# Sharing the per-state scaling of the transposed delta-u blocks between the Scalar engine and GpSimd, with the main loop of the Scalar engine rearranged to match

A Trainium2 kernel in raw Bass, reviewed for correctness before it was run.

## The reference

~~~python
import numpy as np
import jax
import jax.numpy as jnp
def _softmax(x, axis=-1):
    return jax.nn.softmax(x, axis=axis)
def _gelu(x):
    return jax.nn.gelu(x, approximate=True)
def _silu(x):
    return jax.nn.silu(x)
def _sigmoid(x):
    return jax.nn.sigmoid(x)
def _layernorm(x, axis=-1, eps=1e-05):
    m = jnp.mean(x, axis=axis, keepdims=True)
    v = jnp.var(x, axis=axis, keepdims=True)
    return (x - m) / jnp.sqrt(v + eps)
def _scatter_add(tgt, idx, src, axis=0):
    return tgt.at[idx].add(src)
def _segment_sum(src, seg, n):
    return jax.ops.segment_sum(src, seg, n)
kernel_name = 'mk_adaln_d1_jaxref_r8_a5ae19'
def setup_inputs(seed: int=0):
    np.random.seed(seed)
    _w = jnp.asarray
    def _L0_attn_setup():
        import jax, jax.numpy as jnp
        import numpy as np
        B, L, D = (4, 128, 128)
        DI, DS, DC, DR = (256, 16, 4, 64)
        def _mamba(x, in_proj, conv_w, conv_b, x_proj, dt_w, dt_b, A_log, Dsk, out_proj):
            xz = x @ in_proj.T
            xh, z = jnp.split(xz, 2, axis=-1)
            xp = jnp.pad(xh, ((0, 0), (DC - 1, 0), (0, 0)))
            Ls = xh.shape[1]
            xc = conv_b + sum((xp[:, k:k + Ls, :] * conv_w[:, k] for k in range(DC)))
            xc = jax.nn.silu(xc)
            dbc = xc @ x_proj.T
            dt, Bm, Cm = jnp.split(dbc, [DR, DR + DS], axis=-1)
            delta = jax.nn.softplus(dt @ dt_w.T + dt_b)
            A = -jnp.exp(A_log)
            def step(h, inp):
                u_t, d_t, B_t, C_t = inp
                h = h * jnp.exp(d_t[:, :, None] * A) + (d_t * u_t)[:, :, None] * B_t[:, None, :]
                return (h, jnp.einsum('bds,bs->bd', h, C_t))
            inps = (jnp.moveaxis(xc, 1, 0), jnp.moveaxis(delta, 1, 0), jnp.moveaxis(Bm, 1, 0), jnp.moveaxis(Cm, 1, 0))
            h0 = jnp.zeros((x.shape[0], DI, DS), x.dtype)
            _, ys = jax.lax.scan(step, h0, inps)
            y = jnp.moveaxis(ys, 0, 1) + xc * Dsk
            y = y * jax.nn.silu(z)
            return y @ out_proj.T
        key = jax.random.key(seed)
        ks = jax.random.split(key, 24)
        rn = lambda k, shape, s=0.02: s * jax.random.normal(k, shape, jnp.float32)
        inp = {'x': jax.random.normal(ks[0], (B, L, D), jnp.float32)}
        for i, p in enumerate(('f', 'b')):
            o = 1 + i * 8
            inp[f'in_proj_{p}'] = rn(ks[o], (2 * DI, D))
            inp[f'conv_w_{p}'] = rn(ks[o + 1], (DI, DC), 0.2)
            inp[f'conv_b_{p}'] = rn(ks[o + 2], (DI,), 0.1)
            inp[f'x_proj_{p}'] = rn(ks[o + 3], (DR + 2 * DS, DI))
            inp[f'dt_w_{p}'] = rn(ks[o + 4], (DI, DR), 0.1)
            inp[f'dt_b_{p}'] = rn(ks[o + 5], (DI,), 0.5)
            inp[f'A_log_{p}'] = jnp.log(jnp.broadcast_to(jnp.arange(1.0, DS + 1.0, dtype=jnp.float32), (DI, DS))) + 0.0
            inp[f'D_{p}'] = jnp.ones((DI,), jnp.float32)
            inp[f'out_proj_{p}'] = rn(ks[o + 6], (D, DI))
        inp['ln_w'] = jnp.ones((D,), jnp.float32)
        inp['ln_b'] = jnp.zeros((D,), jnp.float32)
        return inp
    _L0_attn_in = _L0_attn_setup()
    def _L0_ffn_setup():
        import jax, jax.numpy as jnp
        import numpy as np
        B, S, H, E, K, F = (4, 256, 128, 8, 64, 512)
        key = jax.random.key(seed)
        k0, k1, k2, k3 = jax.random.split(key, 4)
        sc = lambda d: 1.0 / np.sqrt(d).astype(np.float32)
        return {'x': jax.random.normal(k0, (B, S, H), jnp.float32), 'Wg': jax.random.normal(k1, (E, H), jnp.float32) * sc(H), 'W1': jax.random.normal(k2, (E, H, F), jnp.float32) * sc(H), 'b1': jnp.zeros((E, F), jnp.float32), 'W2': jax.random.normal(k3, (E, F, H), jnp.float32) * sc(F), 'b2': jnp.zeros((E, H), jnp.float32)}
    _L0_ffn_in = _L0_ffn_setup()
    _L0_c = _w((lambda *s: np.random.randn(*s).astype(np.float32) * 0.05)(2, 128))
    _L0_wmod = _w((lambda *s: np.random.randn(*s).astype(np.float32) * 0.05)(128, 6 * 128) * 128 ** (-0.5))
    _d = {'L0_attn_x': _L0_attn_in['x'], 'L0_attn_in_proj_f': _L0_attn_in['in_proj_f'], 'L0_attn_conv_w_f': _L0_attn_in['conv_w_f'], 'L0_attn_conv_b_f': _L0_attn_in['conv_b_f'], 'L0_attn_x_proj_f': _L0_attn_in['x_proj_f'], 'L0_attn_dt_w_f': _L0_attn_in['dt_w_f'], 'L0_attn_dt_b_f': _L0_attn_in['dt_b_f'], 'L0_attn_A_log_f': _L0_attn_in['A_log_f'], 'L0_attn_D_f': _L0_attn_in['D_f'], 'L0_attn_out_proj_f': _L0_attn_in['out_proj_f'], 'L0_attn_in_proj_b': _L0_attn_in['in_proj_b'], 'L0_attn_conv_w_b': _L0_attn_in['conv_w_b'], 'L0_attn_conv_b_b': _L0_attn_in['conv_b_b'], 'L0_attn_x_proj_b': _L0_attn_in['x_proj_b'], 'L0_attn_dt_w_b': _L0_attn_in['dt_w_b'], 'L0_attn_dt_b_b': _L0_attn_in['dt_b_b'], 'L0_attn_A_log_b': _L0_attn_in['A_log_b'], 'L0_attn_D_b': _L0_attn_in['D_b'], 'L0_attn_out_proj_b': _L0_attn_in['out_proj_b'], 'L0_attn_ln_w': _L0_attn_in['ln_w'], 'L0_attn_ln_b': _L0_attn_in['ln_b'], 'L0_ffn_Wg': _L0_ffn_in['Wg'], 'L0_ffn_W1': _L0_ffn_in['W1'], 'L0_ffn_b1': _L0_ffn_in['b1'], 'L0_ffn_W2': _L0_ffn_in['W2'], 'L0_ffn_b2': _L0_ffn_in['b2'], 'L0_c': _L0_c, 'L0_wmod': _L0_wmod}
    _x0 = _d['L0_attn_x']
    _d['L0_attn_x'] = jax.random.normal(jax.random.fold_in(jax.random.key(seed), 1), (2, 1024, 128), dtype=_x0.dtype)
    del _x0
    return _d
def reference(L0_attn_x, L0_attn_in_proj_f, L0_attn_conv_w_f, L0_attn_conv_b_f, L0_attn_x_proj_f, L0_attn_dt_w_f, L0_attn_dt_b_f, L0_attn_A_log_f, L0_attn_D_f, L0_attn_out_proj_f, L0_attn_in_proj_b, L0_attn_conv_w_b, L0_attn_conv_b_b, L0_attn_x_proj_b, L0_attn_dt_w_b, L0_attn_dt_b_b, L0_attn_A_log_b, L0_attn_D_b, L0_attn_out_proj_b, L0_attn_ln_w, L0_attn_ln_b, L0_ffn_Wg, L0_ffn_W1, L0_ffn_b1, L0_ffn_W2, L0_ffn_b2, L0_c, L0_wmod):
    def _L0_attn_ref(x, in_proj_f, conv_w_f, conv_b_f, x_proj_f, dt_w_f, dt_b_f, A_log_f, D_f, out_proj_f, in_proj_b, conv_w_b, conv_b_b, x_proj_b, dt_w_b, dt_b_b, A_log_b, D_b, out_proj_b, ln_w, ln_b):
        import jax, jax.numpy as jnp
        import numpy as np
        B, L, D = (4, 128, 128)
        DI, DS, DC, DR = (256, 16, 4, 64)
        def _mamba(x, in_proj, conv_w, conv_b, x_proj, dt_w, dt_b, A_log, Dsk, out_proj):
            xz = x @ in_proj.T
            xh, z = jnp.split(xz, 2, axis=-1)
            xp = jnp.pad(xh, ((0, 0), (DC - 1, 0), (0, 0)))
            Ls = xh.shape[1]
            xc = conv_b + sum((xp[:, k:k + Ls, :] * conv_w[:, k] for k in range(DC)))
            xc = jax.nn.silu(xc)
            dbc = xc @ x_proj.T
            dt, Bm, Cm = jnp.split(dbc, [DR, DR + DS], axis=-1)
            delta = jax.nn.softplus(dt @ dt_w.T + dt_b)
            A = -jnp.exp(A_log)
            def step(h, inp):
                u_t, d_t, B_t, C_t = inp
                h = h * jnp.exp(d_t[:, :, None] * A) + (d_t * u_t)[:, :, None] * B_t[:, None, :]
                return (h, jnp.einsum('bds,bs->bd', h, C_t))
            inps = (jnp.moveaxis(xc, 1, 0), jnp.moveaxis(delta, 1, 0), jnp.moveaxis(Bm, 1, 0), jnp.moveaxis(Cm, 1, 0))
            h0 = jnp.zeros((x.shape[0], DI, DS), x.dtype)
            _, ys = jax.lax.scan(step, h0, inps)
            y = jnp.moveaxis(ys, 0, 1) + xc * Dsk
            y = y * jax.nn.silu(z)
            return y @ out_proj.T
        yf = _mamba(x, in_proj_f, conv_w_f, conv_b_f, x_proj_f, dt_w_f, dt_b_f, A_log_f, D_f, out_proj_f)
        yb = jnp.flip(_mamba(jnp.flip(x, 1), in_proj_b, conv_w_b, conv_b_b, x_proj_b, dt_w_b, dt_b_b, A_log_b, D_b, out_proj_b), 1)
        h = x + yf + yb
        mu = jnp.mean(h, axis=-1, keepdims=True)
        var = jnp.mean(jnp.square(h - mu), axis=-1, keepdims=True)
        return (h - mu) / jnp.sqrt(var + 1e-05) * ln_w + ln_b
    def _L0_ffn_ref(x, Wg, W1, b1, W2, b2):
        import jax, jax.numpy as jnp
        import numpy as np
        B, S, H, E, K, F = (4, 256, 128, 8, 64, 512)
        b, s, h = x.shape
        logits = jnp.einsum('bsh,eh->bse', x, Wg)
        Sm = jnp.swapaxes(jax.nn.softmax(logits, axis=-1), 1, 2)
        G, I = jax.lax.top_k(Sm, K)
        ex = jnp.take_along_axis(x[:, None, :, :], I[..., None], axis=2)
        h1 = jax.nn.gelu(jnp.einsum('bekh,ehf->bekf', ex, W1) + b1[None, :, None, :])
        out = jnp.einsum('bekf,efh->bekh', h1, W2) + b2[None, :, None, :]
        out = G[..., None] * out
        new_x = jnp.zeros_like(x).at[jnp.arange(b)[:, None, None], I].add(out)
        return new_x
    x = L0_attn_x
    mod = (_silu(L0_c) @ L0_wmod).reshape(L0_c.shape[0], 6, 1, -1)
    sa, ca, ga, sb, cb, gb = (mod[:, 0], mod[:, 1], mod[:, 2], mod[:, 3], mod[:, 4], mod[:, 5])
    ga = (2 * (ga >= 0) - 1) * jnp.maximum(jnp.abs(ga), 0.25)
    gb = (2 * (gb >= 0) - 1) * jnp.maximum(jnp.abs(gb), 0.25)
    h = _layernorm(x, axis=-1) * (1 + ca) + sa
    x = x + ga * _L0_attn_ref(h, L0_attn_in_proj_f, L0_attn_conv_w_f, L0_attn_conv_b_f, L0_attn_x_proj_f, L0_attn_dt_w_f, L0_attn_dt_b_f, L0_attn_A_log_f, L0_attn_D_f, L0_attn_out_proj_f, L0_attn_in_proj_b, L0_attn_conv_w_b, L0_attn_conv_b_b, L0_attn_x_proj_b, L0_attn_dt_w_b, L0_attn_dt_b_b, L0_attn_A_log_b, L0_attn_D_b, L0_attn_out_proj_b, L0_attn_ln_w, L0_attn_ln_b)
    h = _layernorm(x, axis=-1) * (1 + cb) + sb
    x = x + gb * _L0_ffn_ref(h, L0_ffn_Wg, L0_ffn_W1, L0_ffn_b1, L0_ffn_W2, L0_ffn_b2)
    return x
_drawn_inputs = setup_inputs
def setup_inputs(seed=0):
    import zlib
    import numpy as np
    out = dict(_drawn_inputs(seed))
    spreads = {'L0_attn_D_f': (1.0, 0.6),
     'L0_attn_D_b': (1.0, 0.6),
     'L0_attn_ln_w': (1.0, 0.2),
     'L0_attn_ln_b': (0.0, 0.3),
     'L0_ffn_b1': (0.0, 0.8),
     'L0_ffn_b2': (0.0, 0.8)}
    factors = {'L0_attn_in_proj_f': 8.0,
     'L0_attn_conv_w_f': 8.0,
     'L0_attn_conv_b_f': 8.0,
     'L0_attn_x_proj_f': 8.0,
     'L0_attn_dt_w_f': 8.0,
     'L0_attn_dt_b_f': 8.0,
     'L0_attn_A_log_f': 8.0,
     'L0_attn_out_proj_f': 8.0,
     'L0_attn_in_proj_b': 8.0,
     'L0_attn_conv_w_b': 8.0,
     'L0_attn_conv_b_b': 8.0,
     'L0_attn_x_proj_b': 8.0,
     'L0_attn_dt_w_b': 8.0,
     'L0_attn_dt_b_b': 8.0,
     'L0_attn_A_log_b': 8.0,
     'L0_attn_out_proj_b': 8.0}
    for name, (base, spread) in spreads.items():
        noise = np.random.default_rng([zlib.crc32(name.encode()), seed]).standard_normal(out[name].shape)
        drawn = base * np.exp(spread * noise) if base else spread * noise
        out[name] = jnp.asarray(drawn.astype(out[name].dtype))
    for name, factor in factors.items():
        out[name] = (out[name] * factor).astype(out[name].dtype)
    return out
~~~

## The kernel before

This version passed the check below.

Parts that the change does not touch are left out, as marked.

~~~python
import numpy as np
import concourse.bass as bass
from concourse import mybir
from contextlib import ExitStack
NB, L, D = 2, 1024, 128
DI, DS, DC, DR = 256, 16, 4, 64
E, TOPK, F = 8, 64, 512
P = 128
NH = DI // P
NBLK = L // P
CH = 512
NCH = L // CH
BPC = CH // P
XD = DR + 2 * DS
NU = 2 * NB
NG = NU * DS
NT = NG * NH
PAD = DC - 1
FC = F // P
NPAIR = E // 2
EPS = 1e-5
NBIAS = 2 * NH
WPARTS = [("a_log", 2 * NH * DS), ("dskip", 2 * NH),
          ("in_x", 2 * DI), ("in_z", 2 * DI), ("xproj", 2 * NH * XD), ("outproj", 2 * NH * D),
          ("wg", E), ("b1", E * FC), ("b2", E), ("bias", 2 * NBIAS), ("convc", 2 * NH * DC)]
WAT, WCOLS = {}, 0
# ... lines 27 to 29 left out
NX = 3
XLO = [L * c // NX for c in range(NX + 1)]
FIRST_ITEMS = ([("B", 0), ("B", 1), ("BT", 0)]
               + [("DT", j) for j in range(4)] + [("DU", j) for j in range(4)])
LAST_ITEMS = [("YT", j) for j in range(4)] + [("O", j) for j in range(2)]
NORM_ITEMS = [("LT", 0), ("LT", 1), ("LG", 0), ("ST", 0), ("ST", 1), ("PT", 0)]
NORM_AT = {8: 0, 9: 1, 11: 2, 12: 3, 13: 4, 14: 5, 15: 6, 30: 7}
POW_AT = (9, 15)
NORM_ITEM_AT = {("LT", 0): 0, ("LT", 1): 1, ("LG", 0): 3, ("ST", 0): 7, ("ST", 1): 8, ("PT", 0): 31}
SOFTMAX_AT, CHOOSE_AT, SLOTS_AT = 6, 10, 28
CHOOSE_STEPS = [t for t in range(CHOOSE_AT, SLOTS_AT) if t % 9 != 0]
assert len(CHOOSE_STEPS) == 2 * (TOPK // 8)
DU_AT = 25
def schedule():
    parts = [[] for _ in range(NT)]
    for u in range(NU):
        items = []
        if u + 1 < NU:
            nxt = u + 1
            items += [("X", 0, nxt), ("X", 1, nxt)]
            items += [(k, j, u - 1) for k, j in LAST_ITEMS] if u > 0 else [("Z", j, u) for j in range(4)]
            items += [("X", j, nxt) for j in range(2, NH * NX)]
            items += [("Z", 0, nxt), ("B", 0, nxt), ("Z", 1, nxt), ("B", 1, nxt), ("Z", 2, nxt), ("BT", 0, nxt)]
            items += [("DT", j, nxt) for j in range(4)] + [("Z", 3, nxt)]
        at = NH * DS * u
        for it in items:
            parts[at] += [(it, 0), (it, 1)]
            at += 1
        assert at <= NH * DS * u + DU_AT
        if u + 1 < NU:
            for j in range(4):
                parts[NH * DS * u + DU_AT + j] += [(("DU", j, u + 1), 0), (("DU", j, u + 1), 1)]
            at = NH * DS * u + DU_AT + 4
        assert at <= NH * DS * (u + 1) - 2
    at = NH * DS * (NU - 1)
    for (k, j), t in NORM_ITEM_AT.items():
        parts[at + t] += [((k, j, 0), 0), ((k, j, 0), 1)]
    for k, j in LAST_ITEMS:
        t = min(t for t in range(3, NH * DS) if not parts[at + t])
        parts[at + t] += [((k, j, NU - 2), 0), ((k, j, NU - 2), 1)]
    ends = [[it for it, p in row if p == 1] for row in parts]
    return parts, [row[0] if row else None for row in ends]
PARTS, ENDS = schedule()
SP_AT = 22
GATES_AT, ADD_LN_AT = 9, (11, 13)
ORDER = [(k, j, 0) for k, j in FIRST_ITEMS]
ORDER += [it for it in ENDS if it is not None]
NLAST = len(ORDER)
ORDER += [(k, j, NU - 1) for k, j in LAST_ITEMS] + [(k, j, 1) for k, j in NORM_ITEMS]
NUMBER = {it: n for n, it in enumerate(ORDER)}
NFIRST = len(FIRST_ITEMS)
BY_ACT = ("B", "DT", "DU", "YT", "LT")
BY_DVE = ("X", "Z", "BT", "O", "LG", "ST", "PT")
def count_of(it, kinds):
    return sum(o[0] in kinds for o in ORDER[:NUMBER[it] + 1])
def product_at(e):
    u, t = divmod(e, DS * NH)
    if u + 1 == NU or t not in (SP_AT + 1, SP_AT + 2):
        return None
    return t - SP_AT - 1
def build_block(nc, x_d, mod_d, wpack_d, bcast_d, dtw_d, w1_d, w2_d, crow_d, out_d):
    fp32 = mybir.dt.float32
    ALU = mybir.AluOpType
    ACT = mybir.ActivationFunctionType
    AX = mybir.AxisListType
    ctx = ExitStack()
    with ctx:
        def sb(name, shape):
            return ctx.enter_context(nc.sbuf_tensor(name, shape, fp32))
        def pb(name, shape):
            return ctx.enter_context(nc.psum_tensor(name, shape, fp32))
        def sem(name):
            return ctx.enter_context(nc.semaphore(name))
# ... lines 103 to 106 left out
        lnv = sb("lnv", [P, 2, D])
        dtw = sb("dtw", [DR, 2, DI])
        area1 = sb("area1", [P, 2, 2, NH, L])
        xc = [area1[:, p, 0] for p in range(2)]
        delta = [area1[:, p, 1] for p in range(2)]
        area2 = sb("area2", [P, 2, 2, NBLK, DI])
        duT = [area2[:, p, 0] for p in range(2)]
        gz = [area2[:, p, 1] for p in range(2)]
        bT = sb("bT", [P, 2, NBLK, DS])
        pre = sb("pre", [P, NH, L])
        xdbl = sb("xdbl", [XD, L])
        th = sb("th", [P, CH])
        dA = sb("dA", [P, 3, L])
        dBuT = sb("dBuT", [P, 2, NBLK, DI])
        hc = sb("hc", [P, 3, L])
        area3 = sb("area3", [P, 6 + NH, L])
# ... lines 123 to 125 left out
        du = yg
        area4 = sb("area4", [P, 2 * DC * DI])
        Aneg = sb("Aneg", [P, 2, NH, DS])
        dskip = sb("dskip", [P, 2, NH, P])
# ... lines 130 to 143 left out
        def bank(it):
            n = NUMBER[it]
            if n >= NLAST:
                return [pro, dBu[1]][(n - NLAST) % 2]
            if n < NFIRST:
                return [pro, yT[:, 0, 0:BPC], yT[:, 0, BPC:NBLK], yT[:, 1, 0:BPC], yT[:, 1, BPC:NBLK]][n % 5]
            return pro
        def flat(b):
            return b[:, :] if len(b.shape) == 2 else b.rearrange("p n t -> p (n t)")
        def x_count(n, u):
            return n if u == 0 else NH + NH * NX * (u - 1) + n
        def wait_x(eng, half, c, u):
            if u == 0:
# ... lines 157 to 159 left out
        def x_part(it):
            c, half = divmod(it[1], NH)
            return half, XLO[c], XLO[c + 1]
        s_x = sem("x_loaded")
        s_w = sem("weights_loaded")
# ... lines 165 to 174 left out
        modt_ready = sem("modt_ready")
        xn_ready = sem("xn_ready")
        xn_turned = sem("xn_turned")
        ht_ready = sem("ht_ready")
        xh_ready = sem("first_projection_ready")
        acc0_ready = sem("first_tap_ready")
        taps_ready = sem("first_taps_ready")
        th0_ready = sem("first_tanh_ready")
        x_ready = sem("x_ready")
        xacc_ready = sem("x_last_tap_ready")
        thx_ready = sem("x_tanh_ready")
        scaled_ready = sem("scaled_bias_ready")
        others_ready = sem("other_weights_ready")
        gab_kept = sem("gab_kept")
        pro_ready = sem("pro_ready")
        item_act = sem("item_act")
        item_dve = sem("item_dve")
        tanh_ready = sem("tanh_ready")
        delta_ready = sem("delta_ready")
        du_ready = sem("du_ready")
        c_stored = sem("c_stored")
        cb_ready = [sem(f"cb_ready{i}") for i in range(3)]
        da_ready = sem("da_ready")
        dbut_ready = sem("dbut_ready")
        dbu_ready = sem("dbu_ready")
        scan_done = sem("scan_done")
        hc_done = sem("hc_done")
        yacc_done = sem("yacc_done")
        gate_done = sem("gate_done")
        act_step = sem("act_step")
        dve_step = sem("dve_step")
        var_ready = sem("var_ready")
        rstd_ready = sem("rstd_ready")
        lnx_ready = sem("lnx_ready")
        exp_ready = sem("exp_ready")
        sm_ready = sem("sm_ready")
        ones_ready = sem("ones_ready")
        pos_ready = sem("pos_ready")
        onehot_ready = sem("onehot_ready")
        gathered = sem("gathered")
        ext_ready = sem("ext_ready")
        slogits_ready = sem("slogits_ready")
        slots_shifted = sem("slots_shifted")
        slots_exp = sem("slots_exp")
        eot_ready = sem("eot_ready")
        eo_turned = sem("eo_turned")
        gcol_ready = sem("gcol_ready")
        up_ready = sem("up_ready")
        gelu_ready = sem("gelu_ready")
        turned = sem("onehot_turned")
        kept_act = sem("onehot_kept_act")
        kept_dve = sem("onehot_kept_dve")
        down_ready = sem("down_ready")
        eo_ready = sem("eo_ready")
        scattered = sem("scattered")
        x2_ready = sem("x2_ready")
        s_w1 = sem("w1_loaded")
        s_w2 = sem("w2_loaded")
        s_out = sem("out_stored")
        def w(name, n=None):
            return wp[:, WAT[name]:WAT[name] + (dict(WPARTS)[name] if n is None else n)]
        def down_bank(q):
            return dBu[0] if q % 2 == 0 else dBu[2]
        def up_bank(q):
            return flat(yT[:, 0, q % 2 * BPC:(q % 2 + 1) * BPC])
        def dtb(dr, half):
            at = WAT["bias"] + NBIAS + dr * NH + half
            return wp[:, at:at + 1]
        def unit(u):
            return u // 2, u % 2, u % 2
        def wait_item(eng, *it):
            if it[0] in BY_ACT:
                eng.wait_ge(item_act, count_of(it, BY_ACT))
            else:
                eng.wait_ge(item_dve, count_of(it, BY_DVE))
        def chunks(u):
            return range(NCH) if u % 2 == 0 else range(NCH - 1, -1, -1)
        def wait_delta(eng, half, u):
            if u == 0:
                wait_item(eng, "DT", half * NCH + NCH - 1, 0)
            else:
                eng.wait_ge(delta_ready, NH * (u - 1) + half + 1)
        def xh(half):
            return yT[:, half].rearrange("p n t -> p (n t)")
        inx = w("in_x").rearrange("p (d c) -> p d c", d=2)
        wz = w("in_z").rearrange("p (d c) -> p d c", d=2)
        xproj = w("xproj").rearrange("p (d h c) -> p d h c", d=2, h=NH)
        outproj = w("outproj").rearrange("p (d h c) -> p d h c", d=2, h=NH)
        gtemp = acc[:, 1, 0:3 * NB, :].rearrange("p n d -> p (n d)").rearrange("p (i s) -> p i s", i=3)
        convc = w("convc").rearrange("p (d h k) -> p d h k", d=2, h=NH)
# ... lines 265 to 273 left out
        onehotT = area2[:, :, :, :, :].rearrange("p a b c d -> p (a b c d)").rearrange(
            "p (b q n t) -> p b q n t", b=NB, q=NPAIR, n=NBLK)
        w1s = dBuT[:, :, :, :].rearrange("p a b c -> p (a b c)").rearrange("p (e f) -> p e f", e=E)
        w2a = area4[:, :].rearrange("p (e c h) -> p e c h", e=4, c=FC)
        thx = area4[:, 0:2 * CH].rearrange("p (i n) -> p i n", i=2)
# ... lines 279 to 305 left out
        def _(sp):
# ... lines 307 to 315 left out
            load_x(1)
            for g in range(NG):
                u, s = divmod(g, DS)
                if s == 0:
                    wait_item(sp, "B", 1, u)
                    sp.dma_start(crow_d[u], xdbl[DR + DS:XD, :]).then_inc(c_stored, 16)
                    sp.wait_ge(c_stored, 16 * (u + 1))
                if g >= 3:
                    sp.wait_ge(hc_done, NH * (g - 2))
                if g == NG - DS // 2:
                    sp.wait_ge(x_ready, x_count(NH * NX, NU - 1))
                    sp.wait_ge(var_ready, 2)
# ... lines 328 to 330 left out
                sp.dma_start(Cb[:, g % 3, :], crow_d[u, s:s + 1, :].partition_broadcast(P)).then_inc(cb_ready[g % 3], 16)
            sp.wait_ge(dbu_ready, NCH * NT)
            sp.dma_start(w1s, w1_d.rearrange("e h f -> h e f")).then_inc(s_w1, 16)
            for b in range(NB):
                for c in range(NCH):
                    ns = slice(c * BPC, (c + 1) * BPC)
                    sp.wait_ge(x2_ready, NCH * b + c + 1)
                    sp.dma_start(out_d[b].rearrange("(n p) d -> p n d", p=P)[:, ns, :], x[:, b, ns, :]).then_inc(s_out, 16)
            sp.wait_ge(s_out, 16 * NB * NCH)
        @block.gpsimd
        def _(g_):
            g_.memset(ident[:, :], 0.0).then_inc(s_c, 1)
            g_.memset(ones[:, :], 1.0).then_inc(s_c, 1)
            g_.memset(mhalf[:, :], -0.5).then_inc(s_c, 1)
            g_.memset(hT[:, :, :], 0.0).then_inc(s_c, 1)
            g_.memset(emask[:, :, :], 0.0).then_inc(s_c, 1)
            g_.iota(iotak[:, :], [[1, TOPK]], base=1, channel_multiplier=0,
                    allow_small_or_imprecise_dtypes=True).then_inc(s_c, 1)
            g_.wait_ge(s_c, 6)
            g_.affine_select(out=ident[:, :], in_=ident[:, :], compare_op=ALU.not_equal, fill=1.0, base=0,
                             pattern=[[-1, P]], channel_multiplier=1).then_inc(s_c, 1)
            g_.wait_ge(s_c, 7)
            g_.affine_select(out=emask[0:64, :, :], in_=emask[0:64, :, :], compare_op=ALU.not_equal, fill=1.0,
                             base=0, pattern=[[-2, NPAIR], [1, E]], channel_multiplier=0).then_inc(s_c, 1)
            g_.wait_ge(s_c, 8)
            g_.affine_select(out=emask[64:P, :, :], in_=emask[64:P, :, :], compare_op=ALU.not_equal, fill=1.0,
                             base=-1, pattern=[[-2, NPAIR], [1, E]], channel_multiplier=0).then_inc(s_c, 1)
            g_.wait_ge(s_c, 9)
            for b in range(NB):
                rs = slice(b * NBLK, (b + 1) * NBLK)
                g_.wait_ge(xvar_ready, b + 1)
                g_.tensor_tensor(rstd[:, rs], rstd[:, rs], mhalf[:, rs], ALU.pow).then_inc(xrstd_ready, 1)
            def pool_du(half, u):
                _, _, par = unit(u)
                wait_delta(g_, half, u)
                wait_x(g_, half, NCH - 1, u)
                g_.tensor_tensor(du[:, half, :], delta[par][:, half, :], xc[par][:, half, :],
                                 ALU.mult).then_inc(du_ready, 1)
            pows = [0]
            def rstd_pow(b):
                pows[0] += 1
                g_.wait_ge(var_ready, pows[0])
                rs = slice(b * NBLK, (b + 1) * NBLK)
                g_.tensor_tensor(rstd[:, rs], rstd[:, rs], mhalf[:, rs], ALU.pow).then_inc(rstd_ready, 1)
            for e in range(NT):
                g = e // NH
                if product_at(e) is not None:
                    pool_du(product_at(e), e // (DS * NH) + 1)
                g_.wait_ge(scan_done, NCH * (e + 1))
                g_.wait_ge(cb_ready[g % 3], 16 * (g // 3 + 1))
                if e >= 3:
                    g_.wait_ge(yacc_done, e - 2)
                g_.tensor_tensor(hc[:, e % 3, :], hs[:, e % 3, :], Cb[:, g % 3, :], ALU.mult).then_inc(hc_done, 1)
                if e - NH * DS * (NU - 2) in POW_AT:
                    rstd_pow(0)
                if e == NH * DS * (NU - 1) + 2:
                    g_.memset(onesr[0], 1.0).then_inc(ones_ready, 1)
            g_.memset(onesr[1], 1.0).then_inc(ones_ready, 1)
            for n in range(2):
                rstd_pow(1)
        @block.scalar
        def _(act):
            cnt = [0]
            def then_wait(ins):
                cnt[0] += 1
                ins.then_inc(act_step, 1)
                act.wait_ge(act_step, cnt[0])
            act.wait_ge(s_m, 16)
            nc.scalar.activation(scT[:, 0, :], cT, ACT.Tanh, scale=0.5).then_inc(tanhc_ready, 1)
            act.wait_ge(s_w, 16)
            nc.scalar.activation(Aneg[:, :, :, :].rearrange("p a b c -> p (a b c)"), w("a_log"),
                                 ACT.Exp).then_inc(aexp_ready, 1)
            act.wait_ge(modt_ready, 1)
            act.wait_ge(s_c, 9)
            def modulate(b):
                act.wait_ge(xn_turned, b + 1)
                for c in range(NCH):
                    src = yT[:, 0, c * BPC:(c + 1) * BPC].rearrange("p n t -> p (n t)") if b == 0 else dBu[1 + c][:, :]
                    last = nc.scalar.activation(hT[:, b, PAD + c * CH:PAD + (c + 1) * CH], src, ACT.Identity,
# ... lines 410 to 412 left out
            def item_a(kind, j, u):
                b, dr, par = unit(u)
                it = (kind, j, u)
                src = flat(bank(it))
                half, c = divmod(j, NCH)
                if kind not in ("BT", "O", "LG", "ST", "PT"):
                    act.wait_ge(pro_ready, NUMBER[it] + 1)
                if kind == "X":
                    half, lo, hi = x_part(it)
                    off = PAD if dr == 0 else 0
                    at = dr * NH + half
                    nc.scalar.activation(xc[par][:, half, lo:hi], src[:, off:off + hi - lo], ACT.Identity,
                                         bias=biasc[:, at:at + 1], scale=convc[:, dr, half, DC - 1:DC]
                                         ).then_inc(xacc_ready, 1)
# ... lines 427 to 432 left out
                elif kind == "DT":
                    dst, func = (delta[par], ACT.Softplus) if u == 0 else (pre, ACT.Identity)
                    nc.scalar.activation(dst[:, half, c * CH:(c + 1) * CH], src, func,
                                         bias=dtb(dr, half)).then_inc(item_act, 1)
                elif kind == "DU":
                    nc.scalar.activation(duT[par][:, c * BPC:(c + 1) * BPC, half * P:(half + 1) * P],
                                         src.rearrange("p (n d) -> p n d", n=BPC), ACT.Copy).then_inc(item_act, 1)
                elif kind == "LT":
                    nc.scalar.activation(lnT[:, u, j * CH:(j + 1) * CH], src, ACT.Identity, bias=modT[:, 3, u:u + 1],
                                         scale=modT[:, 4, u:u + 1]).then_inc(item_act, 1)
                elif kind == "YT":
                    nc.scalar.activation(yg[:, half, c * CH:(c + 1) * CH], src, ACT.Copy).then_inc(item_act, 1)
            def tanh_x(kind, j, u):
                n = NH * NX * (u - 1) + j
                half, lo, hi = x_part((kind, j, u))
                wait_item(act, kind, j, u)
                if n >= 2:
                    act.wait_ge(x_ready, NH + n - 1)
                nc.scalar.activation(thx[:, n % 2, 0:hi - lo], xc[unit(u)[2]][:, half, lo:hi],
                                     ACT.Tanh).then_inc(thx_ready, 1)
            def softplus(u):
                _, _, par = unit(u)
                wait_item(act, "DT", NH * NCH - 1, u)
                for half in range(NH):
                    nc.scalar.activation(delta[par][:, half, :], pre[:, half, :], ACT.Softplus).then_inc(delta_ready, 1)
            def exp_tile(e):
                u, s, half = e // (DS * NH), e // NH % DS, e % NH
                _, dr, par = unit(u)
                if s == 0:
                    wait_delta(act, half, u)
                if e >= 3:
                    act.wait_ge(scan_done, NCH * (e - 2))
                nc.scalar.activation(dA[:, e % 3, :], delta[par][:, half, :], ACT.Exp,
                                     scale=Aneg[:, dr, half, s:s + 1]).then_inc(da_ready, 1)
            def scale_block(g, n):
                u, s = divmod(g, DS)
                _, _, par = unit(u)
                return nc.scalar.activation(dBuT[:, g % 2, n, :], duT[par][:, n, :], ACT.Copy,
                                            scale=bT[:, par, n, s:s + 1])
            def scale_blocks(g, ns):
                u = g // DS
                if g % DS == 0:
                    wait_item(act, "DU", 3, u)
                    wait_item(act, "BT", 0, u)
                if g >= 2:
                    act.wait_ge(dbu_ready, NCH * NH * (g - 1))
                for n in ns:
                    last = scale_block(g, n)
                if n == NBLK - 1:
                    last.then_inc(dbut_ready, 1)
            def logits_exp(b):
                wait_item(act, "LG", 0, b)
                rs = slice(b * NBLK, (b + 1) * NBLK)
                nc.scalar.activation(lg[:, rs, :], lg[:, rs, :], ACT.Exp).then_inc(exp_ready, 1)
            act.wait_ge(scaled_ready, 1)
            for half in range(NH):
                act.wait_ge(xh_ready, half + 1)
                nc.scalar.activation(xc[0][:, half, :], xh(half), ACT.Identity, bias=biasc[:, half:half + 1],
                                     scale=convc[:, 0, half, DC - 1:DC]).then_inc(acc0_ready, 1)
            for half in range(NH):
                act.wait_ge(taps_ready, half + 1)
                nc.scalar.activation(th0[half], xc[0][:, half, :], ACT.Tanh).then_inc(th0_ready, 1)
            nc.scalar.preload_act_table(ACT.Softplus)
            for k, j in FIRST_ITEMS:
                if (k, j) == ("DU", 0):
                    act.wait_ge(others_ready, 1)
                    exp_tile(0)
                    modulate(1)
                item_a(k, j, 0)
            low, high = range(NBLK // 2), range(NBLK // 2, NBLK)
            scale_blocks(0, range(NBLK))
            scale_blocks(1, low)
            for e in range(NT):
                g, half = divmod(e, NH)
                if e + 1 < NT:
                    exp_tile(e + 1)
                first = g + 1 < NG and (g + 1) % DS == 0
                if half == 0:
                    if g + 1 < NG:
                        scale_blocks(g + 1, low if first else high)
                else:
                    if first:
                        scale_blocks(g + 1, high)
                    if g + 2 < NG and (g + 2) % DS != 0:
                        scale_blocks(g + 2, low)
                if e >= 2 and ENDS[e - 2] is not None and ENDS[e - 2][0] == "X":
                    tanh_x(*ENDS[e - 2])
                if e and ENDS[e - 1] is not None:
                    item_a(*ENDS[e - 1])
                if e % (DS * NH) == SP_AT and g // DS + 1 < NU:
                    softplus(g // DS + 1)
                if e == NH * DS * (NU - 1) + SOFTMAX_AT - 1:
                    logits_exp(0)
            for k, j in LAST_ITEMS:
                item_a(k, j, NU - 1)
            def gathered_tokens(b):
                act.wait_ge(gathered, b + 1)
                nc.scalar.activation(exT[:, b, :], dBu[0][:, :], ACT.Identity,
                                     bias=modT[:, 3, b:b + 1], scale=modT[:, 4, b:b + 1]).then_inc(ext_ready, 1)
            def slots_softmax(b):
                act.wait_ge(slots_shifted, b + 1)
                nc.scalar.activation(slg[:, b], slg[:, b], ACT.Exp).then_inc(slots_exp, 1)
            def keep_turned(b, m):
                q, c = divmod(m, NCH)
                act.wait_ge(turned, b * 2 * NPAIR + m + 1)
                nc.scalar.activation(onehotT[:, b, q, c * BPC:(c + 1) * BPC, :], yT[:, 1, c * BPC:(c + 1) * BPC],
                                     ACT.Copy).then_inc(kept_act, 1)
            def keep_down(b, q):
                act.wait_ge(down_ready, b * NPAIR + q + 1)
                for e in (2 * q, 2 * q + 1):
                    last = nc.scalar.activation(eoT[:, e, :], down_bank(q)[:, e % 2 * TOPK:(e % 2 + 1) * TOPK], ACT.Identity,
# ... lines 544 to 584 left out
        def _(dve):
# ... lines 586 to 590 left out
            def x_stats(b):
                rows = range(b * NBLK, (b + 1) * NBLK)
                rs = slice(b * NBLK, (b + 1) * NBLK)
                dve.wait_ge(s_x, 16 * (b + 1))
                for n in rows:
# ... lines 596 to 599 left out
                step(last)
                nc.vector.tensor_scalar(rstd[:, rs], mv[:, rs, 1], EPS, None, ALU.add).then_inc(xvar_ready, 1)
            def x_norm(b):
                dve.wait_ge(xrstd_ready, b + 1)
# ... lines 604 to 610 left out
            dve.wait_ge(tanhc_ready, 1)
            step(nc.vector.tensor_scalar(scT[:, 1, :], cT, 0.5, None, ALU.mult))
            step(nc.vector.scalar_tensor_tensor(scT[:, 2, :], scT[:, 0, :], 1.0, scT[:, 1, :], ALU.add, ALU.mult))
            for b in range(NB):
# ... lines 615 to 618 left out
            nc.vector.tensor_scalar(convc, convc, 0.5, None, ALU.mult)
            nc.vector.tensor_scalar(biasc, biasc, 0.5, None, ALU.mult).then_inc(scaled_ready, 1)
            dve.wait_ge(scaled_ready, 1)
            dve.wait_ge(mod_ready, 1)
            step(nc.vector.tensor_copy(modT[:, :, :], pro[:, 0:6 * NB].rearrange("p (j b) -> p j b", j=6)))
            nc.vector.tensor_scalar(modT[:, 1, :], modT[:, 1, :], 1.0, None, ALU.add)
            nc.vector.tensor_scalar(modT[:, 4, :], modT[:, 4, :], 1.0, None, ALU.add).then_inc(modt_ready, 1)
            def first_taps(half):
                dve.wait_ge(acc0_ready, half + 1)
# ... lines 628 to 725 left out
            def norm_stage(b, stage):
# ... lines 727 to 735 left out
                elif stage in (1, 6):
                    for n in rows:
                        last = nc.vector.bn_aggr(mv[:, n, :], st[:, n, :])
                    step(last)
                    nc.vector.tensor_scalar(rstd[:, rs], mv[:, rs, 1], EPS, None, ALU.add).then_inc(var_ready, 1)
                elif stage in (2, 7):
                    dve.wait_ge(rstd_ready, 2 * b + (1 if stage == 2 else 2))
# ... lines 743 to 757 left out
            def scan_chunk(e, i):
                u, q = e // (DS * NH), NCH * e + i
                c = chunks(u)[i]
                if i == 0:
                    dve.wait_ge(da_ready, e + 1)
                    if e >= 3:
                        dve.wait_ge(hc_done, e - 2)
                dve.wait_ge(dbu_ready, q + 1)
                if i:
                    dve.wait_ge(scan_done, q)
# ... lines 768 to 798 left out
            def slots(b, stage):
# ... lines 800 to 804 left out
                else:
                    nc.vector.tensor_tensor(smW[b], smW[b], smT, ALU.mult).then_inc(pos_ready, 1)
            def build_onehot(b, ns):
                wait_item(dve, "PT", 0, b)
                for n in ns:
# ... lines 810 to 830 left out
            def add_experts(b):
                for c in range(NCH):
                    dve.wait_ge(scattered, NCH * b + c + 1)
                    ns = slice(c * BPC, (c + 1) * BPC)
                    nc.vector.tensor_tensor(x[:, b, ns, :], yT[:, 0, ns, :], x[:, b, ns, :], ALU.add).then_inc(x2_ready, 1)
            first_taps(0)
            first_taps(1)
# ... lines 838 to 921 left out
        def _(pe):
            def mm(out, lhsT, rhs, start, stop):
                return nc.tensor.matmul(out, lhsT, rhs, start=start, stop=stop, skip_group_check=True)
            def turn(out, in_, start, idn=None):
                return nc.tensor.matmul(out, in_, ident[:, :] if idn is None else idn, start=start, stop=True,
                                        is_transpose=True, skip_group_check=True)
# ... lines 928 to 941 left out
            for half in range(NH):
                for c in range(NCH):
                    last = mm(xh(half)[:, c * CH:(c + 1) * CH], inx[:, 0, half * P:(half + 1) * P],
                              hT[:, 0, PAD + c * CH:PAD + (c + 1) * CH], True, True)
# ... lines 946 to 949 left out
            def item_t(it, part):
                kind, j, u = it
                b, dr, par = unit(u)
                n_it = NUMBER[it]
                dst = flat(bank(it))
                half, c = divmod(j, NCH)
                if part == 0 and n_it >= 5:
                    wait_item(pe, *ORDER[n_it - (5 if n_it < NFIRST else 1 if n_it < NLAST + 1 else 2)])
                    if n_it == NFIRST:
# ... lines 959 to 966 left out
                elif kind == "Z":
                    at = PAD + (2 * j + part) * P
                    last = mm(dst[:, part * DI:(part + 1) * DI], hT[:, b, at:at + P], wz[:, dr, :], True, True)
                elif kind == "B":
                    if part == 0:
                        for h in range(NH):
                            wait_x(pe, h, j, u)
                    last = mm(dst[0:XD, :], xproj[:, dr, part, :], xc[par][:, part, j * CH:(j + 1) * CH],
                              part == 0, part == NH - 1)
                elif kind == "BT":
                    if part == 0:
                        wait_item(pe, "B", 1, u)
# ... lines 979 to 981 left out
                elif kind == "DT":
                    at = c * CH + part * CH // 2
                    last = mm(dst[:, part * CH // 2:(part + 1) * CH // 2], dtw[:, dr, half * P:(half + 1) * P],
                              xdbl[0:DR, at:at + CH // 2], True, True)
                elif kind == "DU":
                    if part == 0:
                        pe.wait_ge(du_ready, NH * u + half + 1)
# ... lines 989 to 991 left out
                elif kind == "YT":
                    if part == 0:
                        pe.wait_ge(gate_done, NH * (u + 1))
                    for i in (2 * part, 2 * part + 1):
                        last = turn(dst[:, i * P:(i + 1) * P], gz[par][:, c * BPC + i, half * P:(half + 1) * P], True)
                elif kind == "LT":
                    if part == 0:
# ... lines 999 to 1011 left out
                elif kind == "PT":
                    if part == 0:
                        pe.wait_ge(pos_ready, u + 1)
                    for n in range(part * BPC, (part + 1) * BPC):
                        last = turn(dst[:, n * E:(n + 1) * E], smW[u][:, n * P:(n + 1) * P], True, ident[0:E, 0:E])
                elif kind == "O":
                    if part == 0:
                        wait_item(pe, "YT", 3, u)
                    for i in (2 * part, 2 * part + 1):
                        n = j * BPC + i
                        o = dst[:, i * D:(i + 1) * D]
                        if dr == 0:
                            turn(o, hT[:, b, PAD + n * P:PAD + (n + 1) * P], True)
                        for h in range(NH):
                            last = mm(o, yg[:, h, n * P:(n + 1) * P], outproj[:, dr, h, :],
                                      dr == 1 and h == 0, h == NH - 1)
                if part == 1:
                    last.then_inc(pro_ready, 1)
            def dbu_chunk(e, i):
                u, half = e // (DS * NH), e % NH
                g, q = e // NH, NCH * e + i
                c = chunks(u)[i]
                if half == 0 and i == 0:
                    pe.wait_ge(dbut_ready, g + 1)
                if q >= 3:
                    pe.wait_ge(scan_done, q - 2)
                for k in range(BPC):
                    last = turn(dBu[q % 3][:, k * P:(k + 1) * P],
                                dBuT[:, g % 2, c * BPC + k, half * P:(half + 1) * P], True)
                last.then_inc(dbu_ready, 1)
            def y_start(u, half):
                _, dr, par = unit(u)
                if u > 0:
                    pe.wait_ge(gate_done, NH * (u - 1) + half + 1)
                for n in range(NBLK):
                    mm(yT[:, half, n, :], xc[par][:, half, n * P:(n + 1) * P], dskip[:, dr, half, :],
                       n % BPC == 0, True)
            def y_add(e):
                half = e % NH
                pe.wait_ge(hc_done, e + 1)
                for n in range(NBLK):
                    last = turn(yT[:, half, n, :], hc[:, e % 3, n * P:(n + 1) * P], False)
                last.then_inc(yacc_done, 1)
            for k, j in FIRST_ITEMS:
                if (k, j) == ("DT", 0):
                    pe.wait_ge(s_v, 32)
                if (k, j) == ("DU", 0):
                    turn_xn(1)
                for part in range(2):
# ... lines 1061 to 1063 left out
            pe.wait_ge(gab_kept, 1)
            for i in range(NCH):
                dbu_chunk(0, i)
            for e in range(NT):
                u, t = divmod(e, DS * NH)
                for i in range(NCH):
                    if e + 1 < NT:
                        dbu_chunk(e + 1, i)
# ... lines 1072 to 1075 left out
                if e >= 2:
                    y_add(e - 2)
            def gather(b, ns):
                for n in ns:
                    pe.wait_ge(onehot_ready, b * NBLK + n + 1)
                    last = mm(dBu[0][:, :], lnx[:, b, n, :], onehot[:, b, n, :], n == 0, n == NBLK - 1)
# ... lines 1082 to 1110 left out
            def turn_onehot(b, m):
                q, c = divmod(m, NCH)
                if b == 0 and m >= 2:
                    pe.wait_ge(kept_act, m - 1)
                elif b == 1 and m < 2:
                    pe.wait_ge(kept_act, 2 * NPAIR)
                elif b == 1:
# ... lines 1118 to 1163 left out
            y_add(NT - 2)
            pe.wait_ge(scan_done, NCH * NT)
            gather(0, range(0, 3))
            y_add(NT - 1)
# ... lines 1168 to 1190 left out
def kernel(**inputs):
# ... lines 1192 to 1211 left out
    aps = [nc.dram_tensor(k, v.shape, mybir.dt.from_np(v.dtype), kind="ExternalInput").ap() for k, v in arrays.items()]
    crow = nc.dram_tensor("c_rows", (NU, DS, L), mybir.dt.float32, kind="Internal").ap()
    out = nc.dram_tensor("out", (NB, L, D), mybir.dt.float32, kind="ExternalOutput").ap()
# ... lines 1215 to 1218 left out
~~~

## The change

For each state index the scan input `dBuT` is `duT` scaled by one column of `bT`, in eight blocks that the Scalar engine used to scale alone. The change hands `POOL_BLOCKS = 2` of the eight to GpSimd, as one broadcast multiply in `pool_scale`, so that the Scalar engine's loop carries less work per tile. GpSimd takes the blocks that the scan reaches last: the top two in forward units, the bottom two in backward ones. A new semaphore `dbut_pool` lets the Tensor engine wait for that share only before the last chunk.

~~~diff
--- before.py
+++ after.py
@@ -70,8 +70,9 @@
     ends = [[it for it, p in row if p == 1] for row in parts]
     return parts, [row[0] if row else None for row in ends]
 PARTS, ENDS = schedule()
 SP_AT = 22
+POOL_BLOCKS = 2
 GATES_AT, ADD_LN_AT = 9, (11, 13)
 ORDER = [(k, j, 0) for k, j in FIRST_ITEMS]
 ORDER += [it for it in ENDS if it is not None]
 NLAST = len(ORDER)
@@ -195,8 +196,9 @@
         c_stored = sem("c_stored")
         cb_ready = [sem(f"cb_ready{i}") for i in range(3)]
         da_ready = sem("da_ready")
         dbut_ready = sem("dbut_ready")
+        dbut_pool = sem("dbut_pool_ready")
         dbu_ready = sem("dbu_ready")
         scan_done = sem("scan_done")
         hc_done = sem("hc_done")
         yacc_done = sem("yacc_done")
@@ -236,8 +238,12 @@
         def down_bank(q):
             return dBu[0] if q % 2 == 0 else dBu[2]
         def up_bank(q):
             return flat(yT[:, 0, q % 2 * BPC:(q % 2 + 1) * BPC])
+        def act_blocks(u):
+            return range(NBLK - POOL_BLOCKS) if u % 2 == 0 else range(NBLK - 1, POOL_BLOCKS - 1, -1)
+        def pool_blocks(u):
+            return slice(NBLK - POOL_BLOCKS, NBLK) if u % 2 == 0 else slice(0, POOL_BLOCKS)
         def dtb(dr, half):
             at = WAT["bias"] + NBIAS + dr * NH + half
             return wp[:, at:at + 1]
         def unit(u):
@@ -371,12 +377,31 @@
                 pows[0] += 1
                 g_.wait_ge(var_ready, pows[0])
                 rs = slice(b * NBLK, (b + 1) * NBLK)
                 g_.tensor_tensor(rstd[:, rs], rstd[:, rs], mhalf[:, rs], ALU.pow).then_inc(rstd_ready, 1)
+            def pool_scale(g):
+                u, s = divmod(g, DS)
+                _, _, par = unit(u)
+                ns = pool_blocks(u)
+                if s == 0:
+                    wait_item(g_, "DU", 3, u)
+                    wait_item(g_, "BT", 0, u)
+                if g >= 2:
+                    g_.wait_ge(dbu_ready, NCH * NH * (g - 1))
+                g_.tensor_tensor(dBuT[:, g % 2, ns, :], duT[par][:, ns, :],
+                                 bT[:, par, ns, s:s + 1].to_broadcast([P, POOL_BLOCKS, DI]), ALU.mult).then_inc(dbut_pool, 1)
+            pool_scale(0)
+            pool_scale(1)
             for e in range(NT):
-                g = e // NH
+                g, half = divmod(e, NH)
                 if product_at(e) is not None:
                     pool_du(product_at(e), e // (DS * NH) + 1)
+                if half == NH - 1 and g + 2 < NG:
+                    if (g + 1) % DS == 0:
+                        pool_scale(g + 1)
+                        pool_scale(g + 2)
+                    elif (g + 2) % DS != 0:
+                        pool_scale(g + 2)
                 g_.wait_ge(scan_done, NCH * (e + 1))
                 g_.wait_ge(cb_ready[g % 3], 16 * (g // 3 + 1))
                 if e >= 3:
                     g_.wait_ge(yacc_done, e - 2)
@@ -477,9 +502,9 @@
                 if g >= 2:
                     act.wait_ge(dbu_ready, NCH * NH * (g - 1))
                 for n in ns:
                     last = scale_block(g, n)
-                if n == NBLK - 1:
+                if n == act_blocks(u)[-1]:
                     last.then_inc(dbut_ready, 1)
             def logits_exp(b):
                 wait_item(act, "LG", 0, b)
                 rs = slice(b * NBLK, (b + 1) * NBLK)
@@ -498,26 +523,27 @@
                     act.wait_ge(others_ready, 1)
                     exp_tile(0)
                     modulate(1)
                 item_a(k, j, 0)
-            low, high = range(NBLK // 2), range(NBLK // 2, NBLK)
-            scale_blocks(0, range(NBLK))
-            scale_blocks(1, low)
+            def early(g):
+                return act_blocks(g // DS)[:(NBLK - POOL_BLOCKS) // 2]
+            def late(g):
+                return act_blocks(g // DS)[(NBLK - POOL_BLOCKS) // 2:]
+            scale_blocks(0, act_blocks(0))
+            scale_blocks(1, early(1))
             for e in range(NT):
                 g, half = divmod(e, NH)
                 if e + 1 < NT:
                     exp_tile(e + 1)
                 first = g + 1 < NG and (g + 1) % DS == 0
                 if half == 0:
                     if g + 1 < NG:
-                        scale_blocks(g + 1, low if first else high)
+                        scale_blocks(g + 1, early(g + 1) if first else late(g + 1))
                 else:
                     if first:
-                        scale_blocks(g + 1, high)
+                        scale_blocks(g + 1, late(g + 1))
                     if g + 2 < NG and (g + 2) % DS != 0:
-                        scale_blocks(g + 2, low)
-                if e >= 2 and ENDS[e - 2] is not None and ENDS[e - 2][0] == "X":
-                    tanh_x(*ENDS[e - 2])
+                        scale_blocks(g + 2, early(g + 2))
                 if e and ENDS[e - 1] is not None:
                     item_a(*ENDS[e - 1])
                 if e % (DS * NH) == SP_AT and g // DS + 1 < NU:
                     softplus(g // DS + 1)
@@ -1032,8 +1058,10 @@
                 g, q = e // NH, NCH * e + i
                 c = chunks(u)[i]
                 if half == 0 and i == 0:
                     pe.wait_ge(dbut_ready, g + 1)
+                if half == 0 and i == NCH - 1:
+                    pe.wait_ge(dbut_pool, g + 1)
                 if q >= 3:
                     pe.wait_ge(scan_done, q - 2)
                 for k in range(BPC):
                     last = turn(dBu[q % 3][:, k * P:(k + 1) * P],
~~~

## The check

The check is the build for the chip, then a run in the instruction-level simulator with its race detector on. The run must end, and the outputs must be finite and agree with the reference within bounds. The ways it can end:

A. it passes
B. a data race: two accesses to the same memory (SBUF, PSUM or DRAM) that nothing orders, a PSUM bank conflict among them
C. a semaphore race: a wait that different increments can meet, or an increment or clear that is not ordered with a wait and can change what the wait sees
D. deadlock or hang: instructions wait on each other for ever, whether the build finds the cycle, the simulator stops, or the run times out
E. NaN or inf turns up in an output or on the way
F. wrong values: finite, but they differ from the reference by more than the check allows
G. a read of memory that was never written or still holds another tile's data, or an access out of bounds
H. the build refuses the kernel: no space, an operand or instruction that the hardware rules do not allow, or a check of the builder such as low-precision accumulation
I. the chip stops the program with an error

## The review, before the run

**Block coverage.** In even units `act_blocks` is 0..5 and `pool_blocks` is 6..7. In odd units they are 7..2 and 0..1. Together they cover all eight blocks without overlap. `early` and `late` each take three of the Scalar engine's six. The increment test `n == act_blocks(u)[-1]` (5 or 2) fires once per group, on the `late` call or on the whole-range call for group 0.

**Consumer order.** PE waits for `dbut_ready >= g + 1` before the first chunk and `dbut_pool >= g + 1` before the chunk with `i == NCH - 1`. Even units visit chunks 0, 1, and blocks 6..7 lie in chunk 1. Odd units visit 1, 0, and blocks 0..1 lie in chunk 0. So the first chunk reads no GpSimd block. The second half of the same group follows in PE order. Safe.

**Counts on `dbut_pool`.** Groups 0 and 1 come before the loop. After that each odd `e` adds group `g + 2`. At the last group of a unit it adds `g + 1` and `g + 2`, and the preceding trip is skipped by `(g + 2) % DS != 0`. All 64 groups appear once and in order. Only GpSimd increments this semaphore.

**Reuse of `dBuT`.** `pool_scale` waits for `dbu_ready >= NCH * NH * (g - 1)`, which is 4(g-1) chunks, so both tiles of group g-2 have been turned. This matches the Scalar engine's wait.

**Reuse of `duT` and `bT`.** The next writes to the same parity follow PE items issued after PE waited for `dbut_pool`. The DU items also follow a later GpSimd product. Safe.

**New waits in GpSimd's queue.** At t = 31 `pool_scale` needs DU 3 of the next unit. Its PE item ends at step 28 and the Scalar engine keeps it at 29, both before GpSimd's wait. Its products at t = 23 and 24 come earlier in its own queue. The wait for 4(g+1) chunks at e = 2g+1 needs scans only up to the first chunk of tile 2g. Those do not depend on the `hc` that GpSimd is about to issue. No cycle here.

**Operands.** `dBuT`, `duT` and `bT` are all SBUF, so the Trainium skill's rule that GpSimd cannot touch PSUM ("PSUM — Partial Sum Buffer") is kept. The shapes are [128, 2, 256], with `bT` broadcast from [128, 2, 1]. fp32 throughout, and the same product as before.

**The Scalar engine's loop: least trusted.** The edit also deletes `if e >= 2 and ENDS[e - 2] is not None and ENDS[e - 2][0] == "X": tanh_x(*ENDS[e - 2])`. `tanh_x` is still defined, but the diff adds no other call. It is the visible producer of `thx` and of `thx_ready`, and it belonged to every X item after unit 0. That is NH * NX = 6 per unit over units 1..3, or 18 increments that are now zero.

The remaining protocol still expects them. `item_a` for X writes the last tap and increments `xacc_ready`. DVE adds the other taps and increments `item_dve`. The SiLU then needs the tanh before `x_ready` can rise. The DVE lines are not shown, but the earlier version passed with the race detector on, so the DVE read of `thx` must be ordered after the Scalar engine's write, most likely by a wait on `thx_ready`. The first such wait asks for 1 while the semaphore stays at 0.

The first X item of unit 1 is scheduled at e = 0, so DVE should stop within the first few tiles of unit 0. Its scans stop with it. GpSimd then waits on `scan_done`, and PE on `scan_done` or `hc_done`. The Scalar engine waits on `scan_done` in `exp_tile`.

Later waits confirm that nothing bypasses the missing step. `wait_x` in the B items of unit 1 and in `pool_du` needs `x_ready` beyond unit 0's two counts. SP waits for `x_count(6, 3)` = 20. No increment on another engine replaces the tanh.

A race or a wrong value would need DVE to read `thx` without waiting, which the passing predecessor makes unlikely. The new multiply precedes the stall and looks legal to build.

Chances: A 2%, B 1%, C 1%, D 92%, E 1%, F 1%, G 1%, H 1%, I 0%.

Forecast: D.

## The result

The version deadlocked.

~~~text
DeadlockException: Deadlock detected!
simulate(): machine quiescent with 50 timeline(s) still parked — deadlock:
  core 0 I-1006: parked on SemWait { wait: SyncWait { sync_type: semaphore, id: 139, ant_name: Some("dbu_ready"), wait_mode: sem_ge_imm, wait_value: Some(12), wait_reg: None }, receive_overhead_ns: 8 }
  core 0 I-1007: parked on DeviceAcquire { device: Engine { engine: Activation, component: WAIT_STAGE }, role: OTHER, parts: DeviceParts { mask: 65535, mode: 0 } }
  core 0 I-1008: parked on DeviceAcquire { device: Engine { engine: Activation, component: WAIT_STAGE }, role: OTHER, parts: DeviceParts { mask: 65535, mode: 0 } }
  core 0 I-1010: parked on DeviceAcquire { device: Engine { engine: Activation, component: WAIT_STAGE }, role: OTHER, parts: DeviceParts { mask: 65535, mode: 0 } }
  core 0 I-1012: parked on DeviceAcquire { device: Engine { engine: Activation, component: WAIT_STAGE }, role: OTHER, parts: DeviceParts { mask: 65535, mode: 0 } }
  core 0 I-1014: parked on DeviceAcquire { device: Engine { engine: Activation, component: WAIT_STAGE }, role: OTHER, parts: DeviceParts { mask: 65535, mode: 0 } }
  core 0 I-1015: parked on DeviceAcquire { device: Engine { engine: Activation, component: WAIT_STAGE }, role: OTHER, parts: DeviceParts { mask: 65535, mode: 0 } }
  core 0 I-1016: parked on DeviceAcquire { device: Engine { engine: Activation, component: WAIT_STAGE }, role: OTHER, parts: DeviceParts { mask: 65535, mode: 0 } }
  core 0 I-1018: parked on DeviceAcquire { device: Engine { engine: Activation, component: WAIT_STAGE }, role: OTHER, parts: DeviceParts { mask: 65535, mode: 0 } }
  core 0 I-1024: parked on DeviceAcquire { device: Engine { engine: Activation, component: ISSUE_QUEUE }, role: OTHER, parts: DeviceParts { mask: 65535, mode: 0 } }
  core 0 I-2206: parked on SemWait { wait: SyncWait { sync_type: semaphore, id: 122, ant_name: Some("x_tanh_ready"), wait_mode: sem_ge_imm, wait_value: Some(1), wait_reg: None }, receive_overhead_ns: 7 }
  core 0 I-2209: parked on DeviceAcquire { device: Engine { engine: DVE, component: WAIT_STAGE }, role: OTHER, parts: DeviceParts { mask: 65535, mode: 0 } }
  core 0 I-261: parked on SemWait { wait: SyncWait { sync_type: semaphore, id: 140, ant_name: Some("scan_done"), wait_mode: sem_ge_imm, wait_value: Some(10), wait_reg: None }, receive_overhead_ns: 8 }
  core 0 I-3828: parked on DeviceAcquire { device: Engine { engine: PE, component: WAIT_STAGE }, role: OTHER, parts: DeviceParts { mask: 65535, mode: 0 } 
~~~

## The repair

A later version passed the same check. Against the failing version:

~~~diff
--- before.py
+++ after.py
@@ -537,18 +537,20 @@
                 first = g + 1 < NG and (g + 1) % DS == 0
                 if half == 0:
                     if g + 1 < NG:
                         scale_blocks(g + 1, early(g + 1) if first else late(g + 1))
                 else:
                     if first:
                         scale_blocks(g + 1, late(g + 1))
                     if g + 2 < NG and (g + 2) % DS != 0:
                         scale_blocks(g + 2, early(g + 2))
+                if e >= 2 and ENDS[e - 2] is not None and ENDS[e - 2][0] == "X":
+                    tanh_x(*ENDS[e - 2])
                 if e and ENDS[e - 1] is not None:
                     item_a(*ENDS[e - 1])
                 if e % (DS * NH) == SP_AT and g // DS + 1 < NU:
                     softplus(g // DS + 1)
                 if e == NH * DS * (NU - 1) + SOFTMAX_AT - 1:
                     logits_exp(0)
             for k, j in LAST_ITEMS:
                 item_a(k, j, NU - 1)
             def gathered_tokens(b):
~~~

## Why

**The fault.** The edit to the Scalar engine's main loop removed `if e >= 2 and ENDS[e - 2] is not None and ENDS[e - 2][0] == "X":` together with `tanh_x(*ENDS[e - 2])`. The function `tanh_x` stayed, but no printed line calls it any more. Its activation is the printed producer of `thx` and carries `.then_inc(thx_ready, 1)`. `thx_ready` is the semaphore named `x_tanh_ready`.

In the earlier version the call ran for every X item of units 1 to 3. That is NH * NX = 6 per unit, 18 increments. After the edit there are none, while the Vector engine still waits for them.

**How the message comes about.** `schedule()` puts `("X", 0, 1)` in `parts[0]`, so `ENDS[0]` is that item. `item_a` handles it in the Scalar engine's trip e = 1, and `tanh_x` would have followed in trip e = 2. The Vector engine needs that tanh to finish the item. Instruction I-2206 is parked on `x_tanh_ready` with `wait_value: Some(1)`, and the next Vector entry is queued behind it.

The other stops follow from the Vector engine standing still, because it raises `scan_done`:

- **Scalar engine.** I-1006 waits for `dbu_ready` >= 12. In `scale_blocks` the value is NCH * NH * (g - 1) = 4(g - 1), so g = 4. The first such wait is `early(4)` in trip e = 5. `pool_scale(4)` has the same value, but GpSimd reaches it only after passing `scan_done` >= 10, which is still unmet. In the same Scalar trip `exp_tile(6)` comes first and waits for NCH * (6 - 2) = 8. So at least 8 scan chunks were done.
- **GpSimd.** I-261 waits for `scan_done` >= 10. In its loop that is NCH * (e + 1) with e = 4. The Scalar engine's own wait for 10 lies in `exp_tile(7)`, after the place where it is stopped. PE's lies at q = 12, after the twelfth dBu chunk, which is not complete.
- **PE.** The twelfth chunk is q = 11, and it needs `scan_done` >= 9. With 8 chunks scanned, PE can get no further than that.

In code order, the missing call belongs in the Scalar engine's trip 2, and that engine is stopped later, in trip 5. Its wait is therefore a result of the missing tanh and does not hold it back. This is not a closed ring that began with a wait. It is a wait with no producer, and the other printed waits queue behind it.

**The repair.** It consists only of putting the two lines back, after the `scale_blocks` calls and before `item_a`. It changes nothing else and passes the same check. That restores both the data in `thx` and the increments, so it cures the fault and does not merely quiet the check.

The GpSimd share has nothing to do with the deadlock. `pool_scale`, `dbut_pool`, `act_blocks`, `early`, `late` and PE's extra wait are all unchanged in the version that passed.

**Not settled.** The Vector engine's lines for X items are left out, so the exact place of its wait in the scan order cannot be read. PE's entries are cut off after the first, which names no semaphore, so its wait for 9 is the reading that fits and is not shown. A `scan_done` of 9, with PE held by another item, is not excluded.

## On a chip

The fault would hang a chip too, because no instruction raises `thx_ready` and the Vector engine's wait could never be met. This rests on the code and on the Trainium skill's page "Debugging Trainium Hangs", which lists an unsatisfiable set of semaphore waits as a cause of kernel hangs; a chip run is not shown.

## The review in hindsight

The review was right, and the deciding step was to read the deletion as a change of its own: "`tanh_x` is still defined, but the diff adds no other call." It then counted 18 missing increments and inferred the unprinted Vector wait from the fact that the earlier version passed with the race detector on. Its forecast that "The first such wait asks for 1 while the semaphore stays at 0" is what I-2206 shows.

One detail was wrong: "The Scalar engine waits on `scan_done` in `exp_tile`." In trip 5, `exp_tile(6)` needs only 8 scan chunks and passes. `scale_blocks(4, early(4))` comes next and needs 12 dBu chunks, and that is where the dump has it. Working both thresholds out for that trip would have shown that either wait could stop the engine, depending on the scan count at which the Vector engine halts, which the printed lines do not give. The verdict did not depend on it.

## What to carry to other kernels

When a loop is rewritten to share work with another engine, go through the removed lines one by one and find where each removed call or increment is issued afterwards. A function that is still defined but no longer called, with a `then_inc` inside, may leave a wait without a producer: look for the waits on that semaphore and for any other instruction that raises it. In a deadlock dump, look first for the semaphore that no remaining instruction raises; the other parked waits, here `dbu_ready` and `scan_done`, may only be queued behind it.
